# A change to a kernel

A Trainium2 kernel in raw Bass. Each change is traced through the code before it is run; then its result is given, and at the end why.

## The inputs

From the reference program:

~~~python
kernel_name = 'mk_xattn_ffn_d4_seqx_r8_7a6f7d'
~~~

The reference program's inputs, by name, type and shape:

~~~text
x: float32 [8, 256, 128]
ctx_1024: float32 [8, 1601, 128]
mask_BxSxS2_bk0: bool [8, 256, 1601]
L0_xattn_Wq: float32 [128, 128]
L0_xattn_bq: float32 [128]
L0_xattn_Wk: float32 [128, 128]
L0_xattn_bk: float32 [128]
L0_xattn_Wv: float32 [128, 128]
L0_xattn_bv: float32 [128]
L0_xattn_g_t: float32 [128]
L0_xattn_b_t: float32 [128]
L0_xattn_g_k: float32 [128]
L0_xattn_b_k: float32 [128]
L0_xattn_g_v: float32 [128]
L0_xattn_b_v: float32 [128]
L0_ffn_router_w: float32 [16, 128]
L0_ffn_bias: float32 [16]
L0_ffn_gate_w: float32 [16, 128, 128]
L0_ffn_up_w: float32 [16, 128, 128]
L0_ffn_down_w: float32 [16, 128, 128]
L0_ffn_sh_gate_w: float32 [128, 256]
L0_ffn_sh_up_w: float32 [128, 256]
L0_ffn_sh_down_w: float32 [256, 128]
L1_xattn_Wq: float32 [128, 128]
L1_xattn_bq: float32 [128]
L1_xattn_Wk: float32 [128, 128]
L1_xattn_bk: float32 [128]
L1_xattn_Wv: float32 [128, 128]
L1_xattn_bv: float32 [128]
L1_xattn_Wo: float32 [128, 128]
L1_xattn_bo: float32 [128]
L1_ffn_router_w: float32 [16, 128]
L1_ffn_correction_bias: float32 [16]
L1_ffn_gate_w: float32 [16, 128, 32]
L1_ffn_up_w: float32 [16, 128, 32]
L1_ffn_down_w: float32 [16, 32, 128]
L1_ffn_shared_gate_w: float32 [256, 128]
L1_ffn_shared_up_w: float32 [256, 128]
L1_ffn_shared_down_w: float32 [128, 256]
L2_xattn_Wq: float32 [128, 1024]
L2_xattn_bq: float32 [1024]
L2_xattn_Wk: float32 [128, 1024]
L2_xattn_bk: float32 [1024]
L2_xattn_Wv: float32 [128, 1024]
L2_xattn_bv: float32 [1024]
L2_xattn_Wo: float32 [1024, 128]
L2_xattn_bo: float32 [128]
L2_ffn_Wg: float32 [16, 128]
L2_ffn_bias_corr: float32 [16]
L2_ffn_W1: float32 [16, 64, 128]
L2_ffn_W2: float32 [16, 128, 64]
L2_ffn_Ws1: float32 [128, 128]
L2_ffn_Ws2: float32 [128, 128]
L3_xattn_gamma_media: float32 [128]
L3_xattn_beta_media: float32 [128]
L3_xattn_gamma_lat: float32 [128]
L3_xattn_beta_lat: float32 [128]
L3_xattn_Wq: float32 [128, 1024]
L3_xattn_bq: float32 [1024]
L3_xattn_Wkv: float32 [128, 2048]
L3_xattn_bkv: float32 [2048]
L3_xattn_Wo: float32 [1024, 128]
L3_xattn_bo: float32 [128]
L3_ffn_ln1_w: float32 [128]
L3_ffn_ln1_b: float32 [128]
L3_ffn_w_qkv: float32 [128, 384]
L3_ffn_w_proj: float32 [128, 128]
L3_ffn_ln2_w: float32 [128]
L3_ffn_ln2_b: float32 [128]
L3_ffn_gate_w: float32 [128, 8]
L3_ffn_gate_b: float32 [8]
L3_ffn_w1: float32 [8, 128, 512]
L3_ffn_w2: float32 [8, 512, 128]
~~~

## The kernel

This version passes the check below. Parts that the changes do not touch are left out, as marked.

~~~python
from contextlib import ExitStack
import itertools
import numpy as np
import concourse.bass as bass
from concourse import mybir
F32 = mybir.dt.float32
F32R = mybir.dt.float32r
BF16 = mybir.dt.bfloat16
I32 = mybir.dt.int32
U8 = mybir.dt.uint8
ALU = mybir.AluOpType
ACT = mybir.ActivationFunctionType
# ... lines 13 to 16 left out
S = 256
SH = S // P
J_CTX = 1601
CT = -(-J_CTX // P)
CTAIL = J_CTX - (CT - 1) * P
N_TOK = B * S
CHUNK = 512
CTILES = CHUNK // P
# ... lines 25 to 27 left out
LOWEST = -3.0e38
class Attention:
# ... lines 30 to 47 left out
        self.mask = mask
# ... lines 49 to 51 left out
        self.NP = heads // self.HU
# ... lines 53 to 68 left out
        self.KB = -(-self.T // 4)
# ... lines 70 to 77 left out
    def plan(self):
        T, NP, NU, NI = self.T, self.NP, self.NU, self.NI
        slots = [[] for _ in range(NU)]
        def put(u, kind, off, n=0):
            slots[u].append((kind, off, n))
        for u in range(NU):
            put(u, "values", 0 if u >= 2 else -1, (u - 2) % NU)
        for g in range(self.NG):
            at = lambda k: (((g + 1) * self.PPG * T + 2 + k) % NU, -1 if (g + 1) * self.PPG * T + 2 + k >= NU else 0)
            for kind, k, n in [("results", 0, g)] + [
                    ("recip", 2 + (i // 2 if self.small else i), (g, i)) for i in range(self.RP)] + [
                    ("scale", 3 if self.small else 6, g)]:
                u, off = at(k)
# ... lines 91 to 111 left out
        first = lambda p, t: p * T + t
        if self.small:
# ... lines 114 to 126 left out
            for p in range(NP):
                at = lambda q: (0, q) if q < NP else (1, q - NP)
                put(first(p, 0), "keyed", *at(p + 4))
                off, q = at(p + 3)
# ... lines 131 to 134 left out
        else:
# ... lines 136 to 161 left out
            ahead = 3 if deep else 2
# ... lines 163 to 165 left out
            for p in range(NP):
                put(first(p, 0), "keyed", *at(p + ahead))
                off, q = at(p + ahead - 1)
# ... lines 169 to 179 left out
        order = {"mask": 0, "values": 2, "max": 3}
# ... lines 181 to 188 left out
    PREP = ("turn_x", "query", "query_bias", "turn_c", "keyed", "keys", "value_tile", "turn_mask")
    MISC = ("max_rows", "results", "project", "finish")
    def count(self):
# ... lines 192 to 195 left out
        for what in (0, 1, "split"):
# ... lines 197 to 200 left out
            off = {(a[0], a[2]): a[1] for a in plan}
# ... lines 202 to 214 left out
    def use(self, what, b, kind, n=0):
        off, (r_1, r_01, r_all, r_10, r_last) = self.numbered[what]
# ... lines 217 to 221 left out
        before = len(r_1) + len(r_01)
# ... lines 223 to 270 left out
def build_attention(nc, c, io, x_in, x_out):
    T, H, W, HU, NP, NG, NU, NI = c.T, c.H, c.W, c.HU, c.NP, c.NG, c.NU, c.NI
    JP = T * P
# ... lines 274 to 277 left out
    with ExitStack() as ctx, ExitStack() as done:
        sb = lambda name, shape, dt=F32: ctx.enter_context(nc.sbuf_tensor(f"{c.name}_{name}", shape, dt))
        pb = lambda name, shape, dt=F32: ctx.enter_context(nc.psum_tensor(f"{c.name}_{name}", shape, dt))
# ... lines 281 to 318 left out
        if c.ones_column:
            spread = sb("spread", [P, P])
# ... lines 321 to 362 left out
        mx = sb("mx", [P, 2, SH, HU, 1 if c.small else len(c.M_CH)])
# ... lines 364 to 379 left out
        if c.mask:
            mask_u8 = sb("mask_u8", [P, SH, J_CTX], U8)
            mask_n = sb("mask_n", [P, SH, JP], BF16)
            mask_t = sb("mask_t", [P, 2, T, S], BF16)
            junk, stub = sb("junk", [P, 4, 512], BF16), sb("stub", [P, 4])
        score = [pb(f"score{k}", [P, 512]) for k in range(2)]
# ... lines 386 to 392 left out
        bias_mm, bias_ok = sem("bias_mm"), sem("bias_ok")
# ... lines 394 to 399 left out
        s_ok, exp_ok, pv_ok, acc_ok, oraw_ok, on_ok = [sem(n) for n in (
# ... lines 401 to 471 left out
        def _(pe):
# ... lines 473 to 498 left out
            def ready(b, kind, n=0, user=None):
                s = c.bank[kind, n]
                if user is None or c.bank[user] != s:
                    pe.wait_ge(aux_free[s], c.use(s, b, kind, n) + 1)
# ... lines 503 to 518 left out
            def turn_x(b, par, n):
# ... lines 520 to 525 left out
            def query(b, par, g):
# ... lines 527 to 544 left out
            def keys(b, par, n):
# ... lines 546 to 553 left out
                ready(b, "turn_c", c.KB - 1, ("value_tile", n))
# ... lines 555 to 631 left out
            def values(b, par, u):
                p, t = u // T, u % T
                g = p // c.PPG
                rws = c.tail if t == T - 1 else P
                pe.wait_ge(exp_ok, b * NU + (u + 1))
                if p % c.PPG == 0 and t == 0 and not (isinstance(b, int) and b * NG + g < 2):
                    pe.wait_ge(on_ok, b * NG + g)
                if c.v_cols and t == 0 and p % (NP // 2) == 0:
                    ready(b, "value_tile", (p // (NP // 2), T - 1))
                bank = res[(par * NG + g) % 2]
                pr = probs[0:rws, (par * NU + u) % c.PS, :]
                if c.v_block == 128:
                    mm = pe.matmul(bank[:, 0:W], src[0:rws, par, t, :], pr, start=(t == 0), stop=(t == T - 1))
                else:
                    for e in range(HU):
                        h = p * HU + e
                        at = (h % (P // c.v_block)) * c.v_block
                        mm = pe.matmul(bank[at:at + c.v_block, 0:S], v[0:rws, t, h * c.v_block:(h + 1) * c.v_block],
                                       pr[:, e * S:(e + 1) * S], start=(t == 0), stop=(t == T - 1))
                mm.then_inc(pv_ok, 1)
# ... lines 652 to 676 left out
            def finish(b, par, n):
# ... lines 678 to 682 left out
            run(pe, main, none_but(values=values, results=results, project=project, finish=finish, turn_c=turn_c,
                                   turn_x=turn_x, query=query, keyed=keyed, query_bias=query_bias, keys=keys,
# ... lines 685 to 687 left out
        def _(act):
# ... lines 689 to 707 left out
            def turn_x(b, par, n):
                s = full(b, "turn_x")
                act.activation(yt[:, :], aux[s][:, 0:S], ACT.Copy).then_inc(aux_free[s], 1)
            def query(b, par, g):
# ... lines 712 to 730 left out
            def keys(b, par, n):
# ... lines 732 to 756 left out
            def sums(b, par, g):
                if c.ones_column:
                    act.wait_ge(pv_ok, b * NU + (g + 1) * c.PPG * T)
                    act.activation(oraw[:, :], res[(par * NG + g) % 2][:, 0:S], ACT.Copy).then_inc(oraw_ok, 1)
            def main(b, par, u):
                act.wait_ge(s_ok, b * NU + (u + 1))
                if not (isinstance(b, int) and b * NU + u < c.PS):
                    act.wait_ge(pv_ok, b * NU + (u - c.PS + 1))
# ... lines 765 to 770 left out
                act.activation(probs[:, n % c.PS, :], score[n % 2][:, 0:W], ACT.Exp).then_inc(exp_ok, 1)
            run(act, main, none_but(results=results, sums=sums, query=query, turn_c=turn_c, turn_x=turn_x, keyed=keyed, keys=keys,
                                    value_tile=value_tile, turn_mask=turn_mask, max_rows=max_rows))
        if not c.ones_column:
            @block.gpsimd
            def _(pool):
                pool.memset(ones_f[:, :], 1.0).then_inc(const_ok, 1)
                def main(b, par, u):
# ... lines 779 to 782 left out
                    if t:
                        pool.wait_ge(exp_ok, b * NU + (u + 1))
                    if t == 1:
                        pool.tensor_tensor(ac, probs[:, (n - 1) % c.PS, :], probs[:, n % c.PS, :], ALU.add).then_inc(acc_ok, 1)
                    elif t > 1:
                        pool.wait_ge(acc_ok, b * NA + (p * (T - 1) + t - 1))
                        pool.tensor_tensor(ac[0:rws], ac[0:rws], probs[0:rws, n % c.PS, :], ALU.add).then_inc(acc_ok, 1)
                def norm_c(b, par, k):
# ... lines 791 to 794 left out
                    pool.wait_ge(raw_ok, b * c.KB + (k + 1))
# ... lines 796 to 800 left out
        def _(dve):
# ... lines 802 to 809 left out
            dve.nop().then_inc(on_ok, 1)
# ... lines 811 to 845 left out
            if c.key_bias:
# ... lines 847 to 850 left out
                dve.nop().then_inc(bias_ok, 1)
            if c.fold_wo:
                for h in range(H):
                    dve.wait_ge(fold_mm, h + 1)
                    dve.tensor_copy(wfin[:, h, :], score[h % 2][:, 0:P]).then_inc(fold_ok, 1)
                dve.wait_ge(fold_mm, H + 1)
                dve.tensor_tensor(bfin[:, :], aux[0][:, 0:1], bo[:, :], ALU.add).then_inc(fold_ok, 1)
            def norm_x(b, par, n):
# ... lines 859 to 919 left out
            def query(b, par, g):
# ... lines 921 to 932 left out
            def keys(b, par, n):
# ... lines 934 to 940 left out
            def value_tile(b, par, n):
                if not c.stacked:
                    w = slice(n[0] * c.VB, (n[0] + 1) * c.VB)
                    s = full(b, "value_tile", n)
                    dve.tensor_tensor(v[:, n[1], w], aux[s][:, 0:c.VB], bv[:, w], ALU.add).then_inc(aux_free[s], 1)
            def query_bias(b, par, n):
# ... lines 947 to 949 left out
                dve.tensor_tensor(qb[:, :, :], aux[s][:, 0:SH * H].rearrange("p (h n) -> p h n", h=SH),
                                  bqb[:, :].unsqueeze(1).broadcast_to([P, SH, H]), ALU.add).then_inc(aux_free[s], 1)
# ... lines 952 to 963 left out
            def mask(b, par, hf):
# ... lines 965 to 971 left out
            def max_item(b, par, m):
                p, i = m // NI, m % NI
                two = (par * NP + p) % 2
# ... lines 975 to 984 left out
                if c.mask:
                    dve.memset(stub[:, i % 4:i % 4 + 1], 0.0)
                    dve.tensor_tensor_reduce(junk[:, i % 4, 0:hi - lo], mpass[m % 2][:, 0:hi - lo], mask_n[:, hf, lo:hi], 1.0,
                                             LOWEST, ALU.add, ALU.max, out).then_inc(m_free, 1)
# ... lines 989 to 1007 left out
            def max_rows(b, par, p):
# ... lines 1009 to 1011 left out
                two = (par * NP + p) % 2
# ... lines 1013 to 1026 left out
            def scale(b, par, g):
# ... lines 1028 to 1032 left out
                ins.then_inc(on_ok, 1)
            def project(b, par, n):
                s = full(b, "project")
                dve.tensor_scalar(ft[:, :], aux[s][:, 0:S], bfin[:, 0:1], None, ALU.add).then_inc(aux_free[s], 1)
                dve.drain()
                dve.nop().then_inc(ft_ok, 1)
            def finish(b, par, n):
# ... lines 1040 to 1042 left out
                dve.tensor_tensor(xo[:, :, :], half(aux[s][:, 0:S]), base, ALU.add).then_inc(aux_free[s], 1)
# ... lines 1044 to 1049 left out
class Numbered:
    def __init__(self, order, kinds):
        plan = [a for a in order if a[0] in kinds]
        self.off = {(a[0], a[2]): a[1] for a in plan}
        among = lambda *offs: {(a[0], a[2]): k for k, a in enumerate([a for a in plan if a[1] in offs])}
        self.lead, self.first, self.every = among(1), among(0, 1), among(-1, 0, 1)
        self.last, self.after = among(-1, 0), among(-1)
    def place(self, b, kind, n):
        body = b - self.off[kind, n]
        before = len(self.lead) + len(self.first)
# ... lines 1060 to 1070 left out
        body, per, at = self.place(b, kind, n)
        return body * per + at
    def turn(self, b, kind, n, tiles):
        body, per, at = self.place(b, kind, n)
        assert per % tiles == 0
        return at % tiles, body * (per // tiles) + at // tiles
def run_bodies(eng, order, steps):
    def body(b, par, offs):
        for kind, off, n in order:
            if off in offs and kind in steps:
                steps[kind](b + off, (par + off) % 2, n)
    body(-1, 1, (1,))
    body(0, 0, (0, 1))
    with eng.Fori(0, (B - 2) // 2) as i:
        body(i * 2 + 1, 1, (-1, 0, 1))
        body(i * 2 + 2, 0, (-1, 0, 1))
    body(B - 1, 1, (-1, 0))
    body(B, 0, (-1,))
class HeadsPlan:
    H, DH, NG, HG = 16, 8, 4, 4
    JP = CT * P
    NU = NG * CT
    CH, REST = 512, J_CTX - 3 * 512
    MI = 14
    PV = -(-CT // 2)
# ... lines 1096 to 1098 left out
    KB = -(-CT // 4)
    AUX = ("turn_c", "key", "value", "rows", "denominator", "spread", "project", "finish")
    def __init__(self):
        self.order = []
# ... lines 1103 to 1107 left out
    def slot(self, u):
        put = lambda kind, n, off=0: self.order.append((kind, off, n))
# ... lines 1110 to 1114 left out
        ahead = g + 2 if k in late else g + 1
# ... lines 1116 to 1140 left out
def build_heads(nc, io, x_in, x_out):
    c = HeadsPlan()
    NG, NU, JP, KB, CH = c.NG, c.NU, c.JP, c.KB, c.CH
    NT, QC = N_TOK // P, N_TOK // 512
    a = lambda key: io[f"L1a_{key}"]
    with ExitStack() as ctx, ExitStack() as done:
        sb = lambda name, shape, dt=F32: ctx.enter_context(nc.sbuf_tensor(f"L1a_{name}", shape, dt))
        pb = lambda name, shape, dt=F32: ctx.enter_context(nc.psum_tensor(f"L1a_{name}", shape, dt))
# ... lines 1149 to 1171 left out
        keys = sb("keys", [P, 2, NG, JP], F32R)
# ... lines 1173 to 1175 left out
        mx = sb("mx", [P, 2, SH, 2, 2, 4])
# ... lines 1177 to 1187 left out
        blank_ok, ones_ok, bias_mm, bias_ok = sem("blank_ok"), sem("ones_ok"), sem("bias_mm"), sem("bias_ok")
# ... lines 1189 to 1193 left out
        pv_ok, oraw_ok, xo_ok, x_put, xr_got = sem("pv_ok"), sem("oraw_ok"), sem("xo_ok"), sem("x_put"), sem("xr_got")
# ... lines 1195 to 1201 left out
        piece = lambda i: (i // 6, i // 3 % 2, i % 3) if i < 12 else (i - 12, None, 3)
        block = done.enter_context(nc.Block())
        @block.sync
        def _(sp):
# ... lines 1206 to 1209 left out
            def replicate(n, par):
# ... lines 1211 to 1213 left out
                sp.wait_ge(aux_free, c.aux(n, "key", KB - 1) + 1)
# ... lines 1215 to 1219 left out
            def prepare(n, par, more=True):
                if more:
                    sp.wait_ge(aux_free, c.aux(n, "turn_c", KB - 1) + 1)
# ... lines 1223 to 1258 left out
        def _(pe):
# ... lines 1260 to 1268 left out
            def ready(b, kind, n=0):
                pe.wait_ge(aux_free, c.aux(b, kind, n) + 1)
            def queries_all(b, par, n):
# ... lines 1272 to 1282 left out
                pe.wait_ge(bias_ok, 1)
            def scores(b, par, u):
                g, jt = u // CT, u % CT
                tile, before = c.ring.turn(b, "scores", u, c.RING)
                if not (isinstance(before, int) and before == 0):
                    pe.wait_ge(tile_free[tile], before)
                if jt == 0:
                    ready(b, "rows", g)
                for t in range(2):
                    mm = pe.matmul(ring[tile][:, t, :], keys[half_of(t), par, g, jt * P:(jt + 1) * P],
                                   shifted[half_of(t), g % 2, :, :].rearrange("p e q -> p (e q)"), start=True, stop=True)
                mm.then_inc(tile_full[tile], 1)
# ... lines 1295 to 1308 left out
            def values(b, par, n):
                g, pair = n // c.PV, n % c.PV
                tiles = [jt for jt in (2 * pair, 2 * pair + 1) if jt < CT]
                for jt in tiles:
                    tile, before = c.ring.turn(b, "scores", g * CT + jt, c.RING)
                    pe.wait_ge(tile_free[tile], before + 1)
                if pair == 0:
                    if g == 0:
                        ready(b, "value", KB - 1)
                    if not (isinstance(b, int) and b * NG + g == 0):
                        pe.wait_ge(oraw_ok, b * NG + g)
                for jt in tiles:
                    rows = CTAIL if jt == CT - 1 else P
                    for r in range(4):
                        h = 4 * g + r
                        mm = pe.matmul(res[32 * r:32 * r + 32, 0:S], v[0:rows, par, jt, h * c.VE:h * c.VE + 32],
                                       probs[0:rows, (par * NU + g * CT + jt) % c.PS, r // 2, r % 2 * S:(r % 2 + 1) * S],
                                       start=(jt == 0), stop=(jt == CT - 1))
                mm.then_inc(pv_ok, 1)
# ... lines 1328 to 1334 left out
            def key(b, par, k):
# ... lines 1336 to 1338 left out
            def value(b, par, k):
# ... lines 1340 to 1360 left out
            def spread(b, par, k):
                pe.wait_ge(wide_ok, b + 1)
                claim(b, "spread", k)
                for g in (2 * k, 2 * k + 1):
                    for hf in range(SH):
                        at = g % 2 * S + hf * P
                        lhs = rq_wide[:, (hf * NG + g) * 4:(hf * NG + g) * 4 + 4, :].rearrange("p r w -> p (r w)")
                        mm = pe.matmul(aux[:, at:at + P], lhs, ident[:, :], start=True, stop=True)
                mm.then_inc(aux_full, 1)
# ... lines 1370 to 1374 left out
            def finish(b, par, n):
# ... lines 1376 to 1383 left out
        def _(act):
# ... lines 1385 to 1388 left out
            act.activation(bfin[:, :], res[:, 0:1], ACT.Identity, bias=bo[:, 0:1], scale=1.0).then_inc(bias_ok, 1)
# ... lines 1390 to 1407 left out
            def scores(b, par, u):
                tile, before = c.ring.turn(b, "scores", u, c.RING)
                act.wait_ge(tile_full[tile], before + 1)
                if isinstance(b, int) and b == 0 and u < c.PS:
                    if u == 0:
                        act.wait_ge(q_put, 48)
                else:
                    last = u - c.PS
                    if last >= 0:
                        act.wait_ge(pv_ok, b * NG * c.PV + (last // CT * c.PV + last % CT // 2 + 1))
                    else:
                        act.wait_ge(pv_ok, (b - 1) * NG * c.PV + ((last + NU) // CT * c.PV + (last + NU) % CT // 2 + 1))
                act.activation(probs[:, (par * NU + u) % c.PS, :, :], ring[tile][:, :, :], ACT.Exp).then_inc(tile_free[tile], 1)
            def result(b, par, g):
                act.wait_ge(pv_ok, b * NG * c.PV + (g + 1) * c.PV)
# ... lines 1423 to 1427 left out
            def key(b, par, k):
# ... lines 1429 to 1434 left out
            def value(b, par, k):
# ... lines 1436 to 1446 left out
        def _(pool):
            pool.memset(one[:, :], 1.0)
            pool.memset(queries[:, :, :, :, :].bitcast(F32), 0.0)
            pool.memset(keys[:, 0, :, :].bitcast(F32), 0.0).then_inc(blank_ok, 1)
            pool.memset(keys[:, 1, :, :].bitcast(F32), 0.0).then_inc(blank_ok, 1)
            def denominator(b, par, n):
                pool.wait_ge(aux_free, c.aux(b, "denominator", 0) + 1)
                if not (isinstance(b, int) and b == 0):
                    pool.wait_ge(aux_full, c.aux(b - 1, "spread", 1) + 1)
# ... lines 1456 to 1459 left out
        def _(dve):
# ... lines 1461 to 1465 left out
            apply_norm(dve, xn, xall, st, NT).then_inc(xn_ok, 1)
# ... lines 1467 to 1486 left out
            def tops(b, par, n):
# ... lines 1488 to 1491 left out
                if one is None:
                    w = c.REST + c.REST % 2
                    got = ring[tile][:, :, 0:2 * w].rearrange("p t (e j) -> p t e j", e=2)[:, :, :, 0:c.REST]
                    dve.tensor_reduce(mx[:, g % 2, hf, :, :, ch], got, AX, ALU.max).then_inc(tile_free[tile], 1)
# ... lines 1496 to 1509 left out
            def rows(b, par, g):
                full(b, "rows", g)
                dve.tensor_tensor(shifted[:, g % 2, :, :], aux[:, :].rearrange("p (e q) -> p e q", e=2),
                                  queries[:, par, g, :, :].bitcast(F32), ALU.add).then_inc(aux_free, 1)
            def key(b, par, k):
                dve.wait_ge(hi_ok, c.high(b, "key", k) + 1)
                w = span_of(k)
                dve.scalar_tensor_tensor(k_lo[:, w], aux[:, 0:w.stop - w.start], bk[:, 0:1], k_hi[:, w].bitcast(F32),
                                         ALU.add, ALU.subtract).then_inc(aux_free, 1)
# ... lines 1519 to 1521 left out
            def spread(b, par, k):
                full(b, "spread", k)
                dve.tensor_tensor(on[:, 2 * k:2 * k + 2, :], aux[:, :].rearrange("p (g q) -> p g q", g=2),
                                  oraw[:, 2 * k:2 * k + 2, :], ALU.mult).then_inc(aux_free, 1)
            def finish(b, par, n):
                dve.wait_ge(xr_got, b * 16 + 16)
                if not (isinstance(b, int) and b == 0):
                    dve.wait_ge(x_put, b * 16)
                full(b, "finish")
                dve.tensor_tensor(xo[:, :, :], aux[:, 0:S].rearrange("p (h d) -> p h d", h=SH), xr[:, :, :],
                                  ALU.add).then_inc(aux_free, 1)
                dve.drain()
                dve.nop().then_inc(xo_ok, 1)
            run_bodies(dve, c.order, dict(tops=tops, queries=queries_all, shift=shift, rows=rows, key=key, denominator=denominator, spread=spread,
                                          finish=finish))
class MaskedPlan:
    H, DH, NP, NR = 16, 64, 8, 16
    CH, JW = 402, 1608
    KB = -(-CT // 4)
    NT = 7
    RING = ("turn", "turn_c", "turn_x", "query", "key", "value", "spread", "project", "finish")
    SPLIT = ("turn_c", "query", "key")
    def __init__(self):
        self.order = []
        for r in range(self.NR):
            self.slot(r)
        self.ring = Numbered(self.order, self.RING)
        self.split = Numbered(self.order, self.SPLIT)
    def beside(self, r):
        p, odd = divmod(r, 2)
        ahead = (p + 1) % self.NP, (p + 1) // self.NP
        before = (p - 1) % self.NP, 0 if p else -1
        keys = [("key", (ahead[0], 2 * odd + k), ahead[1]) for k in range(2)]
        first = {14: (0, 3), 15: (3, 6), 0: (6, 10), 1: (10, 13)}
# ... lines 1556 to 1564 stand in the diff
    def slot(self, r):
# ... lines 1566 to 1602 stand in the diff
            put("mask", r - 14, 1)
def build_masked(nc, io, x_in, x_out):
    c = MaskedPlan()
    H, DH, NP, NR, CH, JW, KB = c.H, c.DH, c.NP, c.NR, c.CH, c.JW, c.KB
    JP, HV = CT * P, H * DH // 2
    a = lambda key: io[f"L2a_{key}"]
    with ExitStack() as ctx, ExitStack() as done:
        sb = lambda name, shape, dt=F32: ctx.enter_context(nc.sbuf_tensor(f"L2a_{name}", shape, dt))
        pb = lambda name, shape, dt=F32: ctx.enter_context(nc.psum_tensor(f"L2a_{name}", shape, dt))
# ... lines 1612 to 1631 left out
        mask_u8, mask_n = sb("mask_u8", [P, SH, J_CTX], U8), sb("mask_n", [P, SH, JW], BF16)
        stub, mx, nb = sb("stub", [P, 4]), sb("mx", [P, 2, 2, 2]), sb("nb", [P, 2, 2])
        sc = sb("sc", [P, 2, 2, JW])
        sums, rs = sb("sums", [P, 2, SH, 2]), sb("rs", [P, SH, 2])
# ... lines 1636 to 1640 left out
        score = [pb(f"score{e}", [P, 2, 512]) for e in range(2)]
# ... lines 1642 to 1647 left out
        bias_mm, bias_ok, norm_x_ok, mask_ok = sem("bias_mm"), sem("bias_ok"), sem("norm_x_ok"), sem("mask_ok")
        full_ok, hi_ok, cx_free = sem("full_ok"), sem("hi_ok"), sem("cx_free")
        free_ok = [sem(f"free_ok{k}") for k in range(3)]
        s_ok = [sem(f"s_ok{e}") for e in range(2)]
        s_free = [sem(f"s_free{e}") for e in range(2)]
        nb_ok = [sem(f"nb_ok{e}") for e in range(2)]
        exp_ok = [sem(f"exp_ok{e}") for e in range(2)]
        pv_ok, rs_ok, on_ok = sem("pv_ok"), sem("rs_ok"), sem("on_ok")
# ... lines 1656 to 1662 left out
        def done_with(ins, b, kind, n):
            ins.then_inc(free_ok[c.ring.turn(b, kind, n, 3)[0]], 1)
        def wait_done(eng, b, kind, n):
            k, before = c.ring.turn(b, kind, n, 3)
            eng.wait_ge(free_ok[k], before + 1)
        block = done.enter_context(nc.Block())
        @block.sync
        def _(sp):
# ... lines 1671 to 1674 left out
            def load_mask(n):
                for hf in range(SH):
                    sp.dma_start(mask_u8[:, hf, :], io["mask"][n, hf * P:(hf + 1) * P, :]).then_inc(m_got, 16)
# ... lines 1678 to 1704 left out
        def _(pe):
# ... lines 1706 to 1715 left out
            def ready(b, kind, *ns):
                last = {}
                for n in ns:
                    k, before = c.ring.turn(b, kind, n, 3)
                    last[k] = before + 1
                for k in last:
                    pe.wait_ge(free_ok[k], last[k])
# ... lines 1723 to 1726 left out
            def scores(b, par, n):
                r, j = n
                p, hf = divmod(r, 2)
                if hf == 0:
                    if j == 0:
                        ready(b, "query", p)
                    ready(b, "key", (p, 2 * j), (p, 2 * j + 1))
                at = b * 2 * NR + (2 * r + j)
                if not (isinstance(at, int) and at == 0):
                    for e in range(2):
                        pe.wait_ge(s_free[e], at)
                q = slice(hf * P, (hf + 1) * P)
                for k in range(2):
                    w = chunk(2 * j + k)
                    for i, (mine, theirs) in enumerate(((q_hi, k_hi), (q_lo, k_hi), (q_hi, k_lo))):
                        for e in range(2):
                            rows = slice(e * DH, (e + 1) * DH)
                            mm = pe.matmul(score[e][:, k, 0:CH], mine[rows, p % 2, q], theirs[rows, p % 2, w],
                                           start=(i == 0), stop=(i == 2))
                            if k == 1 and i == 2:
# ... lines 1747 to 1754 stand in the diff
                        mm = pe.transpose(bank[0:CTAIL, e * P:(e + 1) * P], sc[:, r % 2, e, (CT - 1) * P:J_CTX], ident[:, :])
                else:
                    for t in range(4):
# ... lines 1758 to 1781 stand in the diff
                bank = claim(b, "turn_c", k)
                for t in tiles_of(k):
                    mm = pe.transpose(bank[:, t % 4 * P:(t % 4 + 1) * P], cx[:, t, :], ident[:, :])
                mm.then_inc(full_ok, 1)
            def turn_x(b, par, hf):
                pe.wait_ge(norm_x_ok, b + 1)
                bank = claim(b, "turn_x", hf)
                pe.transpose(bank[:, 0:P], xn[:, hf, :], ident[:, :]).then_inc(full_ok, 1)
            def query(b, par, p):
                if p == 0:
                    ready(b, "turn_x", 0, 1)
                bank = claim(b, "query", p)
                pe.matmul(bank[:, 0:S], wq[:, p, :], yt[:, :], start=True, stop=True).then_inc(full_ok, 1)
            def key(b, par, n):
                p, ch = n
                if n == (0, 0):
                    ready(b, "turn_c", *range(KB))
                bank = claim(b, "key", n)
                w = slice(p * P, (p + 1) * P)
                three(bank[:, 0:CH], wk_hi[:, w], wk_lo[:, w], kt_hi[:, chunk(ch)], kt_lo[:, chunk(ch)]).then_inc(full_ok, 1)
            def value(b, par, n):
                half, t = n
                bank = claim(b, "value", n)
                w, k = slice(half * HV, (half + 1) * HV), slice(t * P, (t + 1) * P)
                three(bank[:, 0:HV], kt_hi[:, k], kt_lo[:, k], wv_hi[:, w], wv_lo[:, w]).then_inc(full_ok, 1)
            def spread(b, par, p):
                pe.wait_ge(rs_ok, b * NP + (p + 1))
                bank = claim(b, "spread", p)
                for hf in range(SH):
                    mm = pe.matmul(bank[:, hf * P:(hf + 1) * P], rs_wide[:, hf, :, :].rearrange("p e w -> p (e w)"),
                                   ident[:, :], start=True, stop=True)
                mm.then_inc(full_ok, 1)
            def project(b, par, n):
                pe.wait_ge(on_ok, b * NP + NP)
# ... lines 1816 to 1819 left out
            def finish(b, par, hf):
                ready(b, "project", 0)
                bank = claim(b, "finish", hf)
                pe.transpose(bank[:, 0:P], ft[:, hf * P:(hf + 1) * P], ident[:, :]).then_inc(full_ok, 1)
            run_bodies(pe, c.order, dict(scores=scores, turn=turn, values=values, turn_c=turn_c, turn_x=turn_x, query=query,
                                         key=key, value=value, spread=spread, project=project, finish=finish))
        @block.scalar
        def _(act):
# ... lines 1828 to 1831 left out
            act.activation(bfin[:, :], res[:, 0:1], ACT.Identity, bias=bo[:, 0:1], scale=1.0).then_inc(bias_ok, 1)
            def full(b, kind, n=0):
                act.wait_ge(full_ok, c.ring(b, kind, n) + 1)
                return tile_of(b, kind, n)
            def exp(b, par, n):
                r, e = n
                act.wait_ge(nb_ok[e], b * NR + (r + 1))
                act.activation(sc[:, r % 2, e, :], sc[:, r % 2, e, :], ACT.Exp, bias=nb[:, r % 2, e:e + 1], scale=1.0,
                               accum_out=sums[:, r // 2 % 2, r % 2, e:e + 1]).then_inc(exp_ok[e], 1)
# ... lines 1841 to 1847 stand in the diff
                                         ACT.Copy)
                else:
                    t = g % 3 * 4
                    ins = act.activation(pt[:, t:t + 4, g // 3, q], bank[:, :].rearrange("p (t q) -> p t q", t=4), ACT.Copy)
                done_with(ins, b, "turn", n)
            def turn_c(b, par, k):
                bank = full(b, "turn_c", k)
                w = span_of(k)
                act.activation(kt_hi[:, w], bank[:, 0:w.stop - w.start], ACT.Copy).then_inc(hi_ok, 1)
            def turn_x(b, par, hf):
                bank = full(b, "turn_x", hf)
                done_with(act.activation(yt[:, hf * P:(hf + 1) * P], bank[:, 0:P], ACT.Copy), b, "turn_x", hf)
            def query(b, par, p):
                bank = full(b, "query", p)
                act.activation(q_hi[:, p % 2, :], bank[:, 0:S], ACT.Identity, bias=bq[:, p:p + 1], scale=1.0).then_inc(hi_ok, 1)
            def key(b, par, n):
                p, ch = n
                bank = full(b, "key", n)
                act.activation(k_hi[:, p % 2, chunk(ch)], bank[:, 0:CH], ACT.Identity, bias=bk[:, p:p + 1],
                               scale=1.0).then_inc(hi_ok, 1)
            def spread(b, par, p):
                bank = full(b, "spread", p)
                if not (isinstance(b, int) and b * NP + p == 0):
                    act.wait_ge(on_ok, b * NP + p)
                done_with(act.activation(rden[:, :], bank[:, 0:S], ACT.Copy), b, "spread", p)
# ... lines 1873 to 1875 left out
            run_bodies(act, c.order, dict(exp=exp, turn=turn, turn_c=turn_c, turn_x=turn_x, query=query, key=key, spread=spread,
                                          project=project))
        @block.vector
        def _(dve):
            dve.memset(cx[:, CT - 1, :], 0.0).then_inc(zero_ok, 1)
            dve.memset(mask_n[:, :, J_CTX:JW], LOWEST)
            def norm_x(b, par, step):
# ... lines 1883 to 1889 left out
            def mask(b, par, hf):
                dve.wait_ge(m_got, b * 32 + 32)
                ins = dve.tensor_scalar(mask_n[:, hf, 0:J_CTX], mask_u8[:, hf, :], MASKED, -MASKED, ALU.mult, ALU.add)
# ... lines 1893 to 1901 left out
            dve.tensor_tensor(wk_lo[:, :], wk, wk_hi[:, :].bitcast(F32), ALU.subtract)
            dve.tensor_tensor(wv_lo[:, :], wv, wv_hi[:, :].bitcast(F32), ALU.subtract)
            dve.drain()
            dve.nop().then_inc(const_ok, 1)
            def full(b, kind, n=0):
                dve.wait_ge(full_ok, c.ring(b, kind, n) + 1)
                return tile_of(b, kind, n)
# ... lines 1909 to 1930 stand in the diff
                ins = dve.tensor_tensor(kt_lo[:, w], bank[:, 0:w.stop - w.start], kt_hi[:, w].bitcast(F32), ALU.subtract)
                done_with(ins, b, "turn_c", k)
                if k == KB - 1:
                    dve.nop().then_inc(cx_free, 1)
            def query(b, par, p):
                bank = low(b, "query", p)
                ins = dve.scalar_tensor_tensor(q_lo[:, p % 2, :], bank[:, 0:S], bq[:, p:p + 1], q_hi[:, p % 2, :].bitcast(F32),
                                               ALU.add, ALU.subtract)
                done_with(ins, b, "query", p)
            def key(b, par, n):
                p, ch = n
                bank = low(b, "key", n)
                ins = dve.scalar_tensor_tensor(k_lo[:, p % 2, chunk(ch)], bank[:, 0:CH], bk[:, p:p + 1],
                                               k_hi[:, p % 2, chunk(ch)].bitcast(F32), ALU.add, ALU.subtract)
                done_with(ins, b, "key", n)
            def value(b, par, n):
# ... lines 1947 to 1953 stand in the diff
                dve.drain()
                dve.tensor_copy(rs_wide[:, :, :, :].rearrange("p h e w -> p (h e) w"),
                                rs[:, :, :].rearrange("p h e -> p (h e)").unsqueeze(2).broadcast_to([P, 2 * SH, DH])
                                ).then_inc(rs_ok, 1)
            def normal(b, par, p):
                wait_done(dve, b, "spread", p)
                dve.wait_ge(pv_ok, b * NP + (p + 1))
                dve.tensor_tensor(on[:, p, :], res[:, 0:S], rden[:, :], ALU.mult).then_inc(on_ok, 1)
            def finish(b, par, hf):
                if hf == 0:
                    dve.wait_ge(xr_got, b * 16 + 16)
                    if not (isinstance(b, int) and b == 0):
                        dve.wait_ge(x_put, b * 16)
                bank = full(b, "finish", hf)
                done_with(dve.tensor_tensor(xo[:, hf, :], bank[:, 0:P], xr[:, hf, :], ALU.add), b, "finish", hf)
# ... lines 1969 to 1976 stand in the diff
        self.KC, self.KR = chunks, routed
        self.act = act
        self.fill, self.scale = fill, scale
        self.top1 = top1
        self.SEL = max(1, min(E, routed))
        self.share = max(1, routed // E)
        stages = self.STAGES_1 if top1 else self.STAGES_4
        self.norm = max(1, chunks // 8)
        self.turn = self.norm + 1
        start = self.norm + 3
        last = max(chunks - 3, start)
        at = {"statistics": max(0, self.norm - 2), "rsqrt": self.norm - 1, "norm": self.norm}
# ... lines 1989 to 1994 left out
MIXTURES = {
    "L0f": Mixture("L0f", 16, 18, 16, "silu", fill=-1.0, scale=2.5),
    "L1f": Mixture("L1f", 16, 6, 4, "silu", fill=LOWEST),
# ... lines 1998 to 2001 left out
def build_mixture(nc, c, io, x_in, x_out, x_more=None):
    E, KC, KR, CN = c.E, c.KC, c.KR, N_CHUNK
    a = lambda key: io[f"{c.name}_{key}"]
    gated = c.act == "silu"
    EG = E // G
    with ExitStack() as ctx, ExitStack() as done:
        done.callback(lambda: clear(nc, sems))
        sb = lambda name, shape, dt=F32: ctx.enter_context(nc.sbuf_tensor(f"{c.name}_{name}", shape, dt))
        pb = lambda name, shape, dt=F32: ctx.enter_context(nc.psum_tensor(f"{c.name}_{name}", shape, dt))
# ... lines 2011 to 2037 left out
        score = sb("score", [P, CTILES, E])
# ... lines 2039 to 2041 left out
        pair = sb("pair", [P, CTILES, E, E])
# ... lines 2043 to 2067 left out
        def run(eng, hidden, route, finish, finish_at=1):
# ... lines 2069 to 2113 left out
        def _(pe):
            pe.wait_ge(w_in, 16 * len(loads))
            pe.wait_ge(const_ok, 1)
            two = lambda par, k: (par * KC + k) % 2
# ... lines 2118 to 2168 left out
            def finish(n):
# ... lines 2170 to 2177 left out
        def _(act):
# ... lines 2179 to 2196 left out
            def finish(n):
# ... lines 2198 to 2219 left out
        def _(dve):
# ... lines 2221 to 2340 left out
            def finish(n):
# ... lines 2342 to 2346 left out
                dve.tensor_tensor(xo[:, :, :], misc[:, :].rearrange("p (t d) -> p t d", t=CTILES), xr[:, :, :],
                                  ALU.add).then_inc(xo_ok, 1)
# ... lines 2349 to 2351 left out
    x, before = io["x"], {}
# ... lines 2353 to 2355 left out
        before[name] = x
# ... lines 2357 to 2368 left out
def layout(i):
# ... lines 2370 to 2375 left out
    spread = zeros(P, P)
# ... lines 2377 to 2384 left out
    def put(name, **arrays):
        for k, v in arrays.items():
            io[f"{name}_{k}"] = c(v)
# ... lines 2388 to 2393 left out
        put(name, pick=pick.reshape(a.K_ROWS, a.HU))
# ... lines 2395 to 2460 left out
    for name, m in MIXTURES.items():
        E = m.E
# ... lines 2463 to 2468 left out
        put(name, lower=np.broadcast_to(lower, (P, E, E)), upper=np.broadcast_to(lower.T, (P, E, E)),
            sel=sel.reshape(3 * E, m.SEL, P))
    first = lambda w: w.transpose(1, 0, 2).reshape(P, -1)
# ... lines 2472 to 2501 left out
~~~

## The check

Each version is built for the chip and then run in the instruction-level simulator with its race detector on. The run must end, and the outputs must be finite and agree with the reference within bounds. A version can fail by a data race, a semaphore race, a deadlock, NaN or inf, wrong values, a read of memory that it has not written, or a refusal by the build. The simulator fills memory that was never written with NaN and refuses most reads of bytes that still belong to an earlier tile.

## Change 1, to the kernel above

~~~diff
--- before.py
+++ after.py
@@ -1556,9 +1556,9 @@
         second = {2: (0, 1), 3: (1, 2), 4: (2, 4), 5: (4, 6), 6: (6, 8), 7: (8, 10), 8: (10, 12), 9: (12, 13)}
         values = [("value", (0, t), 1 if r >= 14 else 0) for t in range(*first.get(r, (0, 0)))]
         values += [("value", (1, t), 0) for t in range(*second.get(r, (0, 0)))]
-        head = [("spread", before[0], before[1])] if odd else [("query", ahead[0], ahead[1])]
+        head = [] if odd else [("query", ahead[0], ahead[1])]
         if r == 13:
-            return keys + [("turn_c", k, 1) for k in range(self.KB)] + head + [("turn_x", hf, 1) for hf in range(SH)]
+            return keys + [("turn_c", k, 1) for k in range(self.KB)] + [("turn_x", hf, 1) for hf in range(SH)]
         other = {2: [("project", 0, -1)], 3: [("finish", hf, -1) for hf in range(SH)]}.get(r, [])
         mixed = [t for pair in itertools.zip_longest(keys, values) for t in pair if t]
         return (head + mixed if r < 14 else mixed[:1] + head + mixed[1:]) + other
@@ -1566,37 +1566,49 @@
         put = lambda kind, n, off=0: self.order.append((kind, off, n))
         p, odd = divmod(r, 2)
         prev, off = (r - 1) % self.NR, 0 if r else -1
-        before = (p - 1) % self.NP, 0 if p else -1
+        pair, pair_off = (p - 1) % self.NP, 0 if p else -1
         tasks = self.beside(r)
-        places = 5 if odd else 7
-        def some(k):
-            for kind, n, at in tasks[k * len(tasks) // places:(k + 1) * len(tasks) // places]:
-                put(kind, n, at)
-                if kind == "spread":
-                    put("normal", n, at)
-        put("scores", (r, 0))
-        put("turn", (prev, 0), off)
-        if not odd:
+        places = 5 if odd else 10
+        some = lambda *ks: [put(kind, n, at) for k in ks
+                            for kind, n, at in tasks[k * len(tasks) // places:(k + 1) * len(tasks) // places]]
+        turn = lambda *gs: [put("turn", (prev, g), off) for g in gs]
+        if odd:
+            some(0)
+            put("scores", (r, 0))
+            put("max", (r, 0, 0))
+            turn(6)
+            put("max", (r, 0, 1))
+            turn(0)
+            put("spread", pair, pair_off)
+            put("normal", pair, pair_off)
+            turn(1)
+            some(1, 2)
+            put("scores", (r, 1))
+            put("max", (r, 1, 0))
+            put("max", (r, 1, 1))
+            turn(2, 3, 4)
+            some(3)
+            put("exp", (r, 0))
+            turn(5)
+            some(4)
+        else:
+            put("scores", (r, 0))
+            turn(0, 1)
+            some(0)
+            put("max", (r, 0, 0))
+            put("max", (r, 0, 1))
+            some(1, 2, 3, 4)
             put("exp", (prev, 1), off)
-        put("turn", (prev, 1), off)
-        put("turn", (prev, 2), off)
-        some(0)
-        some(1)
-        put("scores", (r, 1))
-        put("turn", (prev, 3), off)
-        put("turn", (prev, 4), off)
-        some(2)
-        put("turn", (prev, 5), off)
-        put("turn", (prev, 6), off)
-        put("exp", (r, 0))
-        some(3)
-        some(4)
-        if not odd:
-            put("values", (before[0], 0), before[1])
+            some(5)
+            put("scores", (r, 1))
+            put("max", (r, 1, 0))
+            turn(2, 6, 3, 4, 5)
+            put("max", (r, 1, 1))
+            some(6, 7, 8, 9)
+            put("exp", (r, 0))
+            put("values", pair, pair_off)
             put("exp", (r, 1))
-            some(5)
-            some(6)
-            put("values", (before[0], 1), before[1])
+            put("sums", pair, pair_off)
         if r in (6, 7, 8):
             put("norm_x", r - 6, 1)
         if r >= 14:
@@ -1747,8 +1759,9 @@
                                 mm.then_inc(s_ok[e], 1)
             def turn(b, par, n):
                 r, g = n
-                if g in (0, 3):
-                    pe.wait_ge(exp_ok[g // 3], b * NR + (r + 1))
+                first = {6: (0, 1)} if r % 2 == 0 else {0: (0,), 6: (1,)}
+                for e in first.get(g, ()):
+                    pe.wait_ge(exp_ok[e], b * NR + (r + 1))
                 bank = claim(b, "turn", n)
                 if g == 6:
                     for e in range(2):
@@ -1758,24 +1771,21 @@
                         at = (g % 3 * 4 + t) * P
                         mm = pe.transpose(bank[:, t * P:(t + 1) * P], sc[:, r % 2, g // 3, at:at + P], ident[:, :])
                 mm.then_inc(full_ok, 1)
-            def values(b, par, n):
-                p, piece = n
-                if piece == 0:
-                    ready(b, "turn", (2 * p + 1, c.NT - 1))
-                    if not (isinstance(b, int) and b * NP + p == 0):
-                        pe.wait_ge(on_ok, b * NP + p)
-                    else:
-                        pe.wait_ge(bias_ok, 1)
-                    if p % (NP // 2) == 0:
-                        ready(b, "value", *((p // (NP // 2), t) for t in range(CT)))
-                for t in (range(7) if piece == 0 else range(7, CT)):
+            def values(b, par, p):
+                ready(b, "turn", (2 * p + 1, c.NT - 2))
+                if not (isinstance(b, int) and b * NP + p == 0):
+                    pe.wait_ge(on_ok, b * NP + p)
+                else:
+                    pe.wait_ge(bias_ok, 1)
+                if p % (NP // 2) == 0:
+                    ready(b, "value", *((p // (NP // 2), t) for t in range(CT)))
+                for t in range(CT):
                     rows = CTAIL if t == CT - 1 else P
                     for e in range(2):
                         h = 2 * p + e
                         mm = pe.matmul(res[e * DH:(e + 1) * DH, 0:S], v[0:rows, t, h * DH:(h + 1) * DH], pt[0:rows, t, e, :],
                                        start=(t == 0), stop=(t == CT - 1))
-                if piece == 1:
-                    mm.then_inc(pv_ok, 1)
+                mm.then_inc(pv_ok, 1)
             def turn_c(b, par, k):
                 if k == 0:
                     pe.wait_ge(c_got, b * 32 + 32)
@@ -1841,7 +1851,7 @@
             def turn(b, par, n):
                 r, g = n
                 bank, q = full(b, "turn", n), slice(r % 2 * P, (r % 2 + 1) * P)
-                if r % 2 == 0 and g == 0 and not (isinstance(b, int) and b * NR + r == 0):
+                if r % 2 == 0 and g == 6 and not (isinstance(b, int) and b * NR + r == 0):
                     act.wait_ge(pv_ok, b * NP + r // 2)
                 if g == 6:
                     ins = act.activation(pt[0:CTAIL, CT - 1, :, q], bank[0:CTAIL, 0:2 * P].rearrange("p (e q) -> p e q", e=2),
@@ -1909,22 +1919,21 @@
             def low(b, kind, n):
                 dve.wait_ge(hi_ok, c.split(b, kind, n) + 1)
                 return tile_of(b, kind, n)
-            def scores(b, par, n):
-                r, j = n
+            def largest(b, par, n):
+                r, j, e = n
                 two = r % 2
-                for e in range(2):
-                    dve.wait_ge(s_ok[e], b * 2 * NR + (2 * r + j + 1))
-                    if j == 0 and not (isinstance(b, int) and b == 0 and r < 2):
-                        wait_done(dve, b - 1 if r < 2 else b, "turn", ((r - 2) % NR, c.NT - 1))
-                    dve.memset(stub[:, 2 * j + e:2 * j + e + 1], 0.0)
-                    w = slice(2 * j * CH, (2 * j + 2) * CH)
-                    dve.tensor_tensor_reduce(sc[:, two, e, w].rearrange("p (k j) -> p k j", k=2), score[e][:, :, 0:CH],
-                                             mask_n[:, r % 2, w].rearrange("p (k j) -> p k j", k=2), 1.0, LOWEST, ALU.add,
-                                             ALU.max, mx[:, two, e, j:j + 1]).then_inc(s_free[e], 1)
-                    if j == 1:
-                        dve.drain()
-                        dve.tensor_scalar(nb[:, two, e:e + 1], mx[:, two, e, 0:1], mx[:, two, e, 1:2], -1.0, ALU.max,
-                                          ALU.mult).then_inc(nb_ok[e], 1)
+                dve.wait_ge(s_ok[e], b * 2 * NR + (2 * r + j + 1))
+                if j == 0 and not (isinstance(b, int) and b == 0 and r < 2):
+                    wait_done(dve, b - 1 if r < 2 else b, "turn", ((r - 2) % NR, c.NT - 2))
+                dve.memset(stub[:, 2 * j + e:2 * j + e + 1], 0.0)
+                w = slice(2 * j * CH, (2 * j + 2) * CH)
+                dve.tensor_tensor_reduce(sc[:, two, e, w].rearrange("p (k j) -> p k j", k=2), score[e][:, :, 0:CH],
+                                         mask_n[:, r % 2, w].rearrange("p (k j) -> p k j", k=2), 1.0, LOWEST, ALU.add,
+                                         ALU.max, mx[:, two, e, j:j + 1]).then_inc(s_free[e], 1)
+                if j == 1:
+                    dve.drain()
+                    dve.tensor_scalar(nb[:, two, e:e + 1], mx[:, two, e, 0:1], mx[:, two, e, 1:2], -1.0, ALU.max,
+                                      ALU.mult).then_inc(nb_ok[e], 1)
             def turn_c(b, par, k):
                 bank = low(b, "turn_c", k)
                 w = span_of(k)
@@ -1947,7 +1956,7 @@
                 half, t = n
                 bank = full(b, "value", n)
                 done_with(dve.tensor_copy(v[:, t, half * HV:(half + 1) * HV], bank[:, 0:HV]), b, "value", n)
-            def spread(b, par, p):
+            def sums_of(b, par, p):
                 for e in range(2):
                     dve.wait_ge(exp_ok[e], b * NR + (2 * p + 2))
                 dve.reciprocal(rs[:, :, :], sums[:, p % 2, :, :])
@@ -1969,8 +1978,8 @@
                 if hf == SH - 1:
                     dve.drain()
                     dve.nop().then_inc(xo_ok, 1)
-            run_bodies(dve, c.order, dict(scores=scores, norm_x=norm_x, mask=mask, turn_c=turn_c, query=query, key=key,
-                                          value=value, spread=spread, normal=normal, finish=finish))
+            run_bodies(dve, c.order, dict(max=largest, norm_x=norm_x, mask=mask, turn_c=turn_c, query=query, key=key,
+                                          value=value, sums=sums_of, normal=normal, finish=finish))
 class Mixture:
     def __init__(self, name, E, chunks, routed, act, fill=0.0, scale=1.0, top1=False):
         self.name, self.E = name, E
~~~

### Trace

1. Hunks in order.
   - `beside`: "spread" leaves the odd-slot task lists, including the r == 13 list.
   - `slot`: `places` is 5 or 10. "max" replaces the DVE side of "scores", "values" becomes one item, "sums" is new, "spread" and "normal" are put directly, and turns and exps are reordered.
   - PE `turn`: new `exp_ok` waits.
   - PE `values`: one piece, waiting on turn `c.NT - 2`.
   - ACT `turn`: the `pv_ok` guard moves from g == 0 to g == 6.
   - DVE `scores` becomes `largest`, one e per call, waiting on turn NT-2.
   - DVE `spread` becomes `sums_of`; the two dictionary lines follow. No buffer, bank or semaphore is added.

2. Are all tasks still placed? Odd slots call some(0), some(1, 2), some(3), some(4), which covers 0..4 of 5. Even slots call some(0), some(1..4), some(5), some(6..9), which covers 0..9 of 10. At r = 13 the eight tasks split at 0, 1, 3, 4, 6, 8. Nothing is lost or doubled. `some` keeps `put(kind, n, at)`, matching `put = lambda kind, n, off=0`. The name `before` is gone from `slot`, and the printed tail does not use it.

3. Does the ring still divide by three? Per body: turn 16*7 = 112, turn_c 4, turn_x 2, query 8, key 32, value 26, spread 8, project 1, finish 2, total 195 = 65*3. So `assert per % tiles == 0` holds. Spread still appears once per odd slot, with pair 7 at offset -1 in slot 1. "max", "sums" and "values" are outside RING. SPLIT counts are unchanged, and ACT and DVE follow the same list.

4. Turn order against `exp_ok`. For even r the turns stand in slot r+1 as 6, 0, 1, 2, 3, 4, 5; `{6: (0, 1)}` makes the first wait for both exps. For odd r they stand in slot r+1 as 0, 1, 2, 6, 3, 4, 5; g = 0 waits for e = 0, and 6 waits for e = 1 before 3, 4, 5 read e = 1. Group 6 reads both halves and comes after both waits. Is a transpose reading `sc` before its exp? No: every `g // 3` is covered by an earlier wait on the same PE queue.

5. NT-2 = 5. Is g = 5 the last turn in both orders? Yes. ACT copies turns in list order on a strict FIFO queue, so `free_ok` of group 5 implies the earlier copies. `ready(b, "turn", (2 * p + 1, c.NT - 2))` therefore covers all of `pt`, with the even row's turns one slot earlier. In `largest`, waiting on `(r - 2, 5)` shows that the transposes of r-2 have read `sc[:, r % 2]`. For r = 2 this is turn (0, 5), in slot 1; for r = 15 it is (13, 5), in slot 14. For r = 0 of batch b it is (14, 5) of b-1, in slot 15 of the earlier body; r = 1 uses (15, 5) of b-1, in slot 0 of this one. All stand before the wait.

6. `pt` overwrite. The first write for pair p is turn (2p, 6) in slot 2p+1, where ACT waits `pv_ok >= b * NP + p`. Values(p-1) stands in slot 2p and increments `pv_ok` to exactly that. Groups 0..5 and the odd row follow on the ACT queue. At p = 0, b = 1 the value is 8: values(7) of batch 0, in slot 0. The moved guard sits on the group that now comes first.

7. Does any wait look forward in the list?
   - Even slot r: scores(r, 0) needs max(r-1, 1, both), in the slot before. Turn(prev, 0) needs exp(prev, 0), put in the odd slot. Exp(prev, 1) needs nb_ok[1] from max(prev, 1, 1). Turn 6 follows exp(prev, 1). Values waits turn 5 and `on_ok` for normal(p-2), in slot r-1. Sums(p-1) waits `exp_ok >= b * NR + 2p` on both, met by exp(prev, 0) and exp(prev, 1), earlier.
   - Odd slot: turn 6 on ACT needs values from slot r-1. Spread needs `rs_ok` from sums in slot r-1. Normal needs spread and `pv_ok`, both earlier. Scores(r, 1) needs max(r, 0, 0) and max(r, 0, 1), both earlier.
   - Query and keys for pair p+1 are in slots 2p and 2p+1, ahead of scores(2p+2).
   Every dependency examined points backwards in one list, so a cycle does not form among these. `claim` is left out; it concerns ring order, which all engines share.

8. `sums_of` is separated from normal: can `rs_wide` be overwritten while PE reads it? DVE order is sums(p-1) in slot 2p, normal(p-1) in 2p+1, sums(p) in 2p+2. Normal runs `wait_done(dve, b, "spread", p)`, after the spread matmul and the ACT copy. That closes it.
   Can `sums` be rewritten before the reciprocal? Exp(2p+2, e) writes the slot of pair p-1's parity, but needs `nb_ok[e]` from max(2p+2, 1, e), behind sums(p-1) on DVE. Closed. The reciprocal-to-copy dependency keeps `dve.drain()`, which matters because the Trainium skill's VectorE page says back-to-back same-engine reads can be stale.

9. `nb` and `mx`: max(r, 1, e) drains, then writes nb[two, e]. The old nb was read by exp(r-2, e), and turn (r-2, 5), awaited at j = 0, lies behind both exps. `score[e]` is reused only after `s_free` of both e.

10. `res` and `rden`: values(p) waits `on_ok >= b * NP + p`, so normal(p-1) has read `res`; normal(p) waits `pv_ok`. ACT spread waits the same `on_ok` before rewriting `rden`. Project, slot 2, waits `on_ok` of 8: normal(7) is in slot 1. Normal(0) in slot 3 rewrites `on[:, 0]` after spread(0), which PE issues after project's matmuls; the PSUM and TensorE pages of the Trainium skill state that matmuls complete in program order.

11. `v`, `k_hi`, `mask_n`: half 1 of `v` is refilled from slot 2, after values(7) in slot 0; half 0 from slot 14, after values(3) in slot 8. Values(4) in slot 10 follows the last half-1 value in slot 9, and values(0) in slot 2 follows half 0's last in slot 1. Keys written in slot 2p replace pair p-1, last read in slot 2p-1. Mask hf = r-14 follows the maxima of slot r.

12. Edges. Body(-1) runs only offset 1 items, unchanged in kind. Body(B) runs turn (15, .), exp (15, 1), values(7), sums(7), spread(7), normal(7), project and finish in that order. Counts end consistently.

13. No fault was found. The riskiest access is ACT's early write of group 6 into `pt`, closed by `act.wait_ge(pv_ok, b * NP + r // 2)` on that group. Next is the `rs_wide` rewrite, closed by normal's `wait_done`. The forecast is a pass, with residual doubt for the lines left out, chiefly `claim`.

Verdict before the run: it passes the check (chance of passing: 88 in 100).

### Result

The version passed the check. It also gave the right result on a Trainium2 chip.

## Why change 1 passed

A near version failed with a data race:

~~~text
RaceCondition: Single-core race (core 0)
READ(L2a_sc) without proper synchronization with prior op WRITE(L2a_sc) which is Activation instruction #994, but this READ is only synchronized with Activation instructions through #993.
Prior Instruction I-18876 : ACT Activation wait:S[L2a_nb_ok0]>=1 out=[dt.float32@L2a_sc_set:[[6432, 128], [1, 1608]], dt.float32@L2a_sums_set:[[8, 128], [1, 1]]] in=[dt.float32@L2a_sc_set:[[6432, 128], [1, 1608]], dt.float32@L2a_nb_set:[[4, 128], [1, 1]], 1, 0] func=ActivationFunctionType.Exp  update:S[L2a_exp_ok0]++1
[cut]
~~~

From that version to this one:

~~~diff
--- before.py
+++ after.py
@@ -1760,6 +1760,7 @@
             def turn(b, par, n):
                 r, g = n
-                if g in (0, 3):
-                    pe.wait_ge(exp_ok[g // 3], b * NR + (r + 1))
+                first = {6: (0, 1)} if r % 2 == 0 else {0: (0,), 6: (1,)}
+                for e in first.get(g, ()):
+                    pe.wait_ge(exp_ok[e], b * NR + (r + 1))
                 bank = claim(b, "turn", n)
                 if g == 6:
~~~

The weakest place is PE `turn` for group 6. It transposes the tail of `sc` for both heads in one go: `sc[:, r % 2, e, (CT - 1) * P:J_CTX]` for e in 0, 1. The change moves it. For even r the order is 6, 0, 1, 2, 3, 4, 5; for odd r it is 0, 1, 2, 6, 3, 4, 5.

The new `first = {6: (0, 1)} if r % 2 == 0 else {0: (0,), 6: (1,)}` puts each `exp_ok` wait on the first group to read that head. Later groups follow on the same queue.

The near version keeps `if g in (0, 3)`. For row 0, group 6 then comes before any `exp_ok[0]` wait, and for odd rows group 6 reads head 1 before group 3 waits. The message fits: the unsynchronised write is the Exp waiting `L2a_nb_ok0` >= 1 and raising `L2a_exp_ok0`, which is `exp` of (0, 0). The reader is not named; it is likely the transpose of group 6, row 0. In the kernel before the change, group 6 came last, so the waits at 0 and 3 covered it.

The deciding rule comes from code and message: the wait must stand before the first read in list order.

The trace in hindsight. Step 4 decided it: it set both turn orders against the new waits and found `exp_ok` of each head awaited before group 6 or any `g // 3` group reads it. The near version's race is the failure that step excludes. One detail of step 12 is loose: in body(B), exp (15, 1) stands between turns (15, 1) and (15, 2), not after all of the row's turns, as step 7 has it. 

The recounts agree: 195 ring items, 65 times 3; eight tasks at r = 13 split at 0, 1, 3, 4, 6, 8; `pv_ok` of 8 before batch 1's first group 6.

Step 7 set `claim` aside as left out, and step 10 relied on the project body, whose lines after the `on_ok` wait are left out. The pass settles the open doubt about `claim` for this version's simulator run, and the chip result was right as well.

To carry over. When a change reorders pieces that share one buffer, find for each half of the buffer which piece now reads it first and check that the producer's wait stands on that piece, especially for a piece that reads both halves.
